# A change to a kernel

A Trainium2 kernel in raw Bass. Each change is traced through the code before it is run; then its result is given, and at the end why.

## The inputs

From the reference program:

~~~python
kernel_name = 'mk_adj_preln_d1_adj_64_7ad53e'
_drawn_inputs = setup_inputs
def setup_inputs(seed: int = 0):
    np.random.seed(seed)
    _w = jnp.asarray
    def _rec_inputs():
        import jax
        import jax.numpy as jnp
        _gk = jax.random.key(seed)
        x = -9.806e-05 + 1 * jax.random.normal(jax.random.fold_in(_gk, 1), (8192, 64), jnp.float32)
        _a = jax.random.bernoulli(jax.random.fold_in(_gk, 2), 0.000488281, (8192, 8192))
        _a = jnp.logical_or(_a, jnp.swapaxes(_a, -1, -2))
        _a = jnp.logical_or(_a, jnp.eye(8192, dtype=bool))
        adj = _a.astype(jnp.int32)
        return x, adj
    x, adj = _rec_inputs()
    def _L0_gnn_setup():
        import jax, jax.numpy as jnp
        import numpy as np
        ALPHA = 0.2
        NEG_BIG = -9000000000000000.0
        key = jax.random.key(seed)
        k1, k2, k3, k4, k5 = jax.random.split(key, 5)
        N, M, F_in, F_out = (8192, 8192, 64, 64)
        item_embs = jax.random.normal(k1, (N, F_in), dtype=jnp.float32)
        entity_embs = jax.random.normal(k2, (M, F_in), dtype=jnp.float32)
        adj = jax.random.randint(k3, (N, M), 0, 2, dtype=jnp.int32)
        W = jax.random.normal(k4, (F_in, F_out), dtype=jnp.float32)
        a = jax.random.normal(k5, (2 * F_out, 1), dtype=jnp.float32)
        return {'item_embs': item_embs, 'entity_embs': entity_embs, 'adj': adj, 'W': W, 'a': a}
    _L0_gnn_all = _L0_gnn_setup()
    _L0_gnn_in = {k: v for k, v in _L0_gnn_all.items() if k in ('entity_embs', 'W', 'a', )}
    del _L0_gnn_all
    return {
        "x": x,
        "adj": adj,
        "L0_gnn_entity_embs": _L0_gnn_in["entity_embs"],
        "L0_gnn_W": _L0_gnn_in["W"],
        "L0_gnn_a": _L0_gnn_in["a"],
    }
def setup_inputs(seed=0):
    import zlib
    import numpy as np
    out = dict(_drawn_inputs(seed))
    spreads = {}
    factors = {}
    for name, (base, spread) in spreads.items():
        noise = np.random.default_rng([zlib.crc32(name.encode()), seed]).standard_normal(out[name].shape)
        drawn = base * np.exp(spread * noise) if base else spread * noise
        out[name] = jnp.asarray(drawn.astype(out[name].dtype))
    for name, factor in factors.items():
        out[name] = (out[name] * factor).astype(out[name].dtype)
    return out
~~~

## The kernel

This version passes the check below. Parts that the changes do not touch are left out, as marked.

~~~python
import concourse.bass as bass
from concourse import mybir
from contextlib import ExitStack
def graph_attention_kernel(nc, x, adj, entity, W, a, out):
    F32, BF16, F8, I32 = mybir.dt.float32, mybir.dt.bfloat16, mybir.dt.float8e4, mybir.dt.int32
    U8 = mybir.dt.uint8
    ALU = mybir.AluOpType
    ACT = mybir.ActivationFunctionType
    AX = mybir.AxisListType
    P = nc.NUM_PARTITIONS
    N, F = x.shape
# ... lines 12 to 32 stand in the diff
    HUGE = 2.0 ** 40
    TINY = 1e-30
    EDGE_BYTE, BARE_BYTE = 184.0, 56.0
    SPREAD = 32.0
    PARTS = 4
    JP, TP = NJ // PARTS, NT // PARTS
    with ExitStack() as es:
        def sb(name, shape, dt=F32):
            return es.enter_context(nc.sbuf_tensor(name, shape, dt))
# ... lines 42 to 45 left out
        codes = sb("codes", [P, RING, GT, CH], F8)
# ... lines 47 to 49 left out
        ent = sb("ent", [P, NJ, FA])
        u_rows = sb("u_rows", [P, 2, GR])
        shifts = sb("shifts", [P, 2, GT, P], BF16)
        expo = sb("expo", [P, NZ, GR])
        weights = sb("weights", [P, NW, GR])
        sumsT = sb("sumsT", [P, GR])
        densT = sb("densT", [P, BANK])
        ones = sb("ones", [P, P])
        ident = sb("ident", [P, P])
# ... lines 59 to 63 left out
        wa_rows = sb("wa_rows", [P, 2, F])
# ... lines 65 to 67 left out
        v_cols = sb("v_cols", [P, NJ])
        u_cols = sb("u_cols", [P, NT])
        u_parts = sb("u_parts", [P, 3, NT], BF16)
        s1x08 = sb("s1x08", [P, NT])
        rstd = sb("rstd", [P, NT])
        shift = sb("shift", [P, NT])
        mean = sb("mean", [P, NT])
        var = sb("var", [P, NT])
        part_max = sb("part_max", [P, 2])
        top = sb("top", [1, 2])
        s2_scale = sb("s2_scale", [P, 1])
        s2_inv = sb("s2_inv", [P, 1])
        big = sb("big", [P, 1])
        chunk_max = sb("chunk_max", [P, 2, GT, NC])
        code_max = sb("code_max", [P, GT])
        row_max = sb("row_max", [P, GT])
        row_lin = sb("row_lin", [P, GT])
# ... lines 85 to 90 stand in the diff
        full_sums = sb("full_sums", [P, GT, FA])
        inv_den = sb("inv_den", [P, GT])
        x_tile = sb("x_tile", [P, GT, F])
        h_tile = sb("h_tile", [P, GT, F])
        neg_tile = sb("neg_tile", [P, GT, F])
        masked_ps = ps("masked_ps", [P, 2, GR])
        acc = ps("acc", [P, GR])
        dens = ps("dens", [P, BANK])
        aux = ps("aux", [P, BANK])
# ... lines 100 to 106 stand in the diff
        s2_top_ps, s1_top_ps = dens[:, 2 * P:2 * P + 1], dens[:, 3 * P:3 * P + 1]
        params_here = sem("params_here")
        ent_here = [sem(f"ent_here{k}") for k in range(PARTS)]
        x_all_here = [sem(f"x_all_here{k}") for k in range(PARTS)]
        adj_here = [sem(f"adj_here{k}") for k in range(NA)]
        x_here, stored = sem("x_here"), sem("stored")
        ident_step, ones_ready = sem("ident_step"), sem("ones_ready")
        wT_turned, wT_copied, wide_ready = sem("wT_turned"), sem("wT_copied"), sem("wide_ready")
        wa_done, wa_copied = sem("wa_done"), sem("wa_copied")
        s2_step, s2_max_turned, s2_max_spread = sem("s2_step"), sem("s2_max_turned"), sem("s2_max_spread")
        s1_step, s1_max_turned, s1_max_spread = sem("s1_step"), sem("s1_max_turned"), sem("s1_max_spread")
        s2_unit_ready, s2_done, s2_copied = sem("s2_unit_ready"), sem("s2_done"), sem("s2_copied")
        ent_sumT_done, ent_sumT_copied = sem("ent_sumT_done"), sem("ent_sumT_copied")
        ent_summed, ent_sum_copied = sem("ent_summed"), sem("ent_sum_copied")
        mean_ready, x_centred, squared = sem("mean_ready"), sem("x_centred"), sem("squared")
        part_step, ln_step, std_ready = sem("part_step"), sem("ln_step"), sem("std_ready")
        consts_ready = sem("consts_ready")
        coded, maxed, row_step, shifts_ready = sem("coded"), sem("maxed"), sem("row_step"), sem("shifts_ready")
        u_done, u_copied = sem("u_done"), sem("u_copied")
        masked, exponent_ready, weights_ready, summed = (sem("masked"), sem("exponent_ready"),
                                                         sem("weights_ready"), sem("summed"))
        sums_copied, sums_turned, turn_taken = sem("sums_copied"), sem("sums_turned"), sem("turn_taken")
        bare_ready, full_step, y_ready = sem("bare_ready"), sem("full_step"), sem("y_ready")
        h_step, res_step, res_ready, neg_ready, exp_ready = (sem("h_step"), sem("res_step"), sem("res_ready"),
                                                             sem("neg_ready"), sem("exp_ready"))
        out_step = sem("out_step")
# ... lines 133 to 142 stand in the diff
        def _(sp):
            sp.dma_start(w_sb[:, :], W[:, :]).then_inc(params_here, 16)
            for k in range(2):
                sp.dma_start(a_sb[:, k:k + 1], a[k * F:(k + 1) * F, :]).then_inc(params_here, 16)
            for k in range(PARTS):
# ... lines 148 to 160 stand in the diff
                             adj[t * P:(t + 1) * P, c * CH:(c + 1) * CH]).then_inc(adj_here[q % NA], 16)
        @block.gpsimd
        def _(pool):
            pool.memset(ent[:, :, F:FA], 1.0).then_inc(ones_ready, 1)
            pool.memset(ident[:, :], 0.0).then_inc(ident_step, 1)
            pool.wait_ge(ident_step, 1)
            pool.affine_select(out=ident[:, :], in_=ident[:, :], compare_op=ALU.not_equal, fill=1.0,
# ... lines 168 to 294 stand in the diff
        def _(dve):
            dve.wait_ge(params_here, 48)
            for k in range(2):
                dve.tensor_copy(a_wide[:, k, :], a_sb[:, k:k + 1].to_broadcast([F, P])).then_inc(wide_ready, 1)
# ... lines 299 to 301 left out
            dve.tensor_copy(wa_rows[:, :, :], wa_ps).then_inc(wa_copied, 1)
            dve.wait_ge(wa_copied, 1)
            for k in range(PARTS):
                part = slice(k * JP, (k + 1) * JP)
                dve.wait_ge(ent_here[k], 16)
                dve.tensor_tensor(ent_prod[:, part, :], ent[:, part, 0:F],
                                  wa_rows[:, 1:2, :].to_broadcast([P, JP, F]), ALU.mult).then_inc(s2_step, 1)
                dve.wait_ge(s2_step, 2 * k + 1)
                dve.tensor_reduce(s2_cols[:, part], ent_prod[:, part, :], AX.X, ALU.add).then_inc(s2_step, 1)
            dve.wait_ge(s2_step, 2 * PARTS)
            dve.scalar_tensor_tensor(out=s2_abs[:, :], in0=s2_cols[:, :], scalar=-1.0, in1=s2_cols[:, :],
                                     op0=ALU.mult, op1=ALU.max).then_inc(s2_step, 1)
            dve.wait_ge(s2_step, 2 * PARTS + 1)
            dve.tensor_reduce(part_max[:, 0:1], s2_abs[:, :], AX.X, ALU.max).then_inc(s2_step, 1)
            def centre(k):
                part = slice(k * TP, (k + 1) * TP)
                dve.wait_ge(mean_ready, k + 1)
# ... lines 319 to 328 stand in the diff
            dve.reciprocal(s2_inv[:, :], s2_scale[:, :]).then_inc(s2_step, 1)
# ... lines 330 to 351 stand in the diff
                dve.wait_ge(ln_step, 2)
                dve.scalar_tensor_tensor(out=shift[:, :], in0=mean[:, :], scalar=-1.0, in1=rstd[:, :],
                                         op0=ALU.mult, op1=ALU.mult).then_inc(ln_step, 1)
                dve.scalar_tensor_tensor(out=s1x08[:, :], in0=s1x08[:, :], scalar=1.0 - SLOPE, in1=rstd[:, :],
                                         op0=ALU.mult, op1=ALU.mult).then_inc(ln_step, 1)
                dve.wait_ge(ln_step, 4)
                dve.scalar_tensor_tensor(out=s2_abs[:, :], in0=s1x08[:, :], scalar=-1.0, in1=s1x08[:, :],
                                         op0=ALU.mult, op1=ALU.max).then_inc(ln_step, 1)
                dve.wait_ge(ln_step, 5)
                dve.tensor_reduce(part_max[:, 1:2], s2_abs[:, :], AX.X, ALU.max).then_inc(s1_step, 1)
            def first_top():
                dve.wait_ge(s1_max_turned, 1)
                dve.tensor_reduce(top[:, 1:2], s1_turned, AX.X, ALU.max).then_inc(s1_step, 1)
            def make_consts():
                dve.wait_ge(s1_max_spread, 1)
                dve.tensor_scalar(big[:, :], s2_scale[:, :], 1.75 * SPREAD, 64.0, ALU.mult,
                                  ALU.add).then_inc(s1_step, 1)
                dve.wait_ge(s1_step, 3)
                dve.scalar_tensor_tensor(out=big[:, :], in0=s1_top_ps, scalar=1.25 / (1.0 - SLOPE), in1=big[:, :],
                                         op0=ALU.mult, op1=ALU.add).then_inc(s1_step, 1)
                dve.wait_ge(s1_step, 4)
                dve.tensor_scalar(v_cols[:, :], s2_cols[:, :], SLOPE - 1.0, big[:, 0:1], ALU.mult,
                                  ALU.subtract).then_inc(consts_ready, 1)
                dve.tensor_scalar(u_cols[:, :], s1x08[:, :], big[:, 0:1], None, ALU.subtract).then_inc(s1_step, 1)
                for k in range(3):
                    dve.wait_ge(s1_step, 5 + 2 * k)
                    dve.tensor_copy(u_parts[:, k, :], u_cols[:, :]).then_inc(s1_step, 1)
                    if k < 2:
                        dve.wait_ge(s1_step, 6 + 2 * k)
                        dve.tensor_tensor(u_cols[:, :], u_cols[:, :], u_parts[:, k, :],
                                          ALU.subtract).then_inc(s1_step, 1)
            def take_max(q):
                g, c, k = chunk_of(q)
                dve.wait_ge(coded, q + 1)
                if g == 0 and k == 0:
                    dve.wait_ge(s2_copied, (c + 1) * CH // GR)
                if q >= 2:
                    dve.wait_ge(maxed, q - 1)
                dve.tensor_tensor_reduce(out=dump[:, q % 2, :], in0=s2_rows[:, c * CH:(c + 1) * CH],
                                         in1=codes[:, code_slot(g, c), k, :].bitcast(U8), scale=1.0, scalar=LOWEST,
# ... lines 392 to 481 stand in the diff
            divide(NG - 1)
        @block.tensor
        def _(pe):
            pe.wait_ge(params_here, 48)
            pe.wait_ge(ident_step, 2)
            pe.transpose(wT_ps, w_sb[:, :], ident[0:F, 0:F]).then_inc(wT_turned, 1)
            pe.wait_ge(wide_ready, 2)
            pe.wait_ge(wT_copied, 1)
# ... lines 490 to 507 stand in the diff
                if q >= 2:
                    pe.wait_ge(s2_copied, q - 1)
                for n in range(GT):
                    j = q * GT + n
                    last = pe.matmul(masked_ps[:, q % 2, n * P:(n + 1) * P],
# ... lines 513 to 518 stand in the diff
            pe.matmul(s1_top_ps, ones[0:1, :], top[:, 1:2], start=True, stop=True).then_inc(s1_max_spread, 1)
            def spread_u(g, h):
                if g == 0 and h == 0:
# ... lines 522 to 532 stand in the diff
                last.then_inc(u_done, 1)
            def mask_step(s):
                g, j = s // NJ, s % NJ
                c = j // JC
                if j == 0:
                    pe.wait_ge(shifts_ready, g + 1)
                if s == 0:
                    pe.wait_ge(s2_copied, M // GR)
# ... lines 541 to 580 stand in the diff
            for s in range(0, NS, 2):
                g, j = s // NJ, s % NJ
                for n in (s + 2, s + 3):
# ... lines 584 to 594 stand in the diff
    import numpy as _np
    import concourse.bacc as _bacc
    from concourse import mybir as _mybir
    from concourse.bass_utils import run_bass_kernel_spmd as _run
    nc = _bacc.Bacc("TRN2", target_bir_lowering=False, num_devices=1)
    arrays, args = {}, []
    for name in _INS:
        v = _np.ascontiguousarray(inputs[name])
        arrays[f"in_{name}"] = v
        args.append(nc.dram_tensor(f"in_{name}", v.shape, _mybir.dt.from_np(v.dtype), kind="ExternalInput").ap())
    args.append(nc.dram_tensor("out_0", inputs['x'].shape, _mybir.dt.float32, kind="ExternalOutput").ap())
# ... lines 606 to 608 left out
~~~

## The check

Each version is built for the chip and then run in the instruction-level simulator with its race detector on. The run must end, and the outputs must be finite and agree with the reference within bounds. A version can fail by a data race, a semaphore race, a deadlock, NaN or inf, wrong values, a read of memory that it has not written, or a refusal by the build. The simulator fills memory that was never written with NaN and refuses most reads of bytes that still belong to an earlier tile. The race detector takes semaphore waits and drains, with what follows from them, as order. Queue order serves between TensorE's matmuls and transposes, except in the row-tile case below; on another engine it does not order a compute instruction's write after an earlier compute instruction's read, whatever the distance. It also counts as data races, when nothing orders them, two engines on one PSUM bank and 32-partition quadrant, reads included; two matmuls from different row tiles of one tiling mode into one bank and quadrant; and two Pool instructions in which different Q7 cores both read or both write the same 16 partitions, the cores being counted from each operand's start partition. A wait on an engine's compute instruction covers its earlier compute instructions. Most reads of SBUF or PSUM bytes last written under another tensor's name are refused, padding included.

## Change 1, to the kernel above

~~~diff
--- before.py
+++ after.py
@@ -12,21 +12,21 @@
     M = entity.shape[0]
     NT, NJ = N // P, M // P
     FA = F + 1
-    GT = 8
+    SIZES = [4] + [8] * 7 + [4]
+    GT = max(SIZES)
     GR = GT * P
-    NG = NT // GT
+    NG = len(SIZES)
+    assert sum(SIZES) == NT
     CH = 2048
     NC = M // CH
     JC = CH // P
-    UPG = GT * NC
-    NQ = NG * UPG
+    NQ = NT * NC
     NS = NG * NJ
-    SPU = NJ // UPG
-    LAG = 1
+    LAG = 2
     RING = 6
     NA, NZ, NW = 2, 2, 4
     BANK = 512
-    HALVES = GR // BANK
+    FT = BANK // P
     SLOPE = 0.2
     EPS = 1e-5
     LOWEST, HIGHEST = -3.0e38, 3.0e38
@@ -85,6 +85,7 @@
         row_top = sb("row_top", [P, GT])
         row_shift = sb("row_shift", [P, GT])
         row_bare = sb("row_bare", [P, 2, GT])
+        den = sb("den", [P, GT])
         bare_sums = sb("bare_sums", [P, GT, FA])
         ent_sum = sb("ent_sum", [P, FA])
         ent_sumT = sb("ent_sumT", [FA, P])
@@ -100,7 +101,8 @@
         def scratch(k):
             return codes[:, 2 + k, :, :].bitcast(F32).rearrange("p a b -> p (a b)").rearrange(
                 "p (t f) -> p t f", f=F)
-        x_all, x_prod, x_sq, ent_prod = scratch(0), scratch(1), scratch(2), scratch(3)
+        ent_prod, x_all, x_prod = scratch(1), scratch(2), scratch(3)
+        x_sq = weights[:, :, :].rearrange("p a b -> p (a b)").rearrange("p (t f) -> p t f", f=F)
         wT_ps, wa_ps = aux[0:F, 0:F], aux[:, P:P + 2 * F].rearrange("p (k f) -> p k f", f=F)
         ent_sumT_ps, ent_sum_ps = aux[0:FA, 2 * P:3 * P], aux[:, 3 * P:3 * P + FA]
         s2_turned, s1_turned = dens[0:1, 0:P], dens[0:1, P:2 * P]
@@ -133,10 +135,42 @@
         block = es.enter_context(nc.Block())
         S2_STEPS = 2 * PARTS + 2
         ROW_STEPS = 6
-        FULL_STEPS = 4
-        ROUNDS = 3
+        HALVES = [n // FT for n in SIZES]
+        ROUNDS = [h + 1 for h in HALVES]
+        first_tile, first_half, first_round, first_full = ([0], [0], [0], [0])
+        for n, h in zip(SIZES, HALVES):
+            first_tile.append(first_tile[-1] + n)
+            first_half.append(first_half[-1] + h)
+            first_round.append(first_round[-1] + h + 1)
+            first_full.append(first_full[-1] + h + 2)
+        chunks = [(g, c, k) for g in range(NG) for c in range(NC) for k in range(SIZES[g])]
+        first_chunk = [NC * t for t in first_tile]
+        def steps_by(q):
+            if q < 0:
+                return 0
+            g = chunks[q][0]
+            return 0 if g == 0 else NJ * (g - 1) + max(0, (q + 1 - first_chunk[g]) * NJ // (NC * SIZES[g]) - LAG)
+        def width(g):
+            return SIZES[g] * P
+        def weight_slot(s):
+            g = s // NJ
+            h = s // NW % 2 if HALVES[g] == 1 else 0
+            return s % NW, slice(h * BANK, h * BANK + width(g))
+        summed_by, last_user = [], []
+        count, users = 0, {}
+        for s in range(NS):
+            halves = HALVES[s // NJ]
+            n, cols = weight_slot(s)
+            spots = [(n, b) for b in range(cols.start // BANK, cols.stop // BANK)]
+            last_user.append(max([users[b] for b in spots if b in users], default=None))
+            for b in spots:
+                users[b] = s
+            per = 2 if halves == 2 else 4
+            if s % per == 0:
+                count += 1
+            summed_by.append(count)
         def chunk_of(q):
-            return q // UPG, q % UPG // GT, q % GT
+            return chunks[q]
         def code_slot(g, c):
             return (NC * g + c) % RING
         @block.sync
@@ -148,13 +182,17 @@
                 sp.dma_start(ent[:, k * JP:(k + 1) * JP, 0:F],
                              entity[k * JP * P:(k + 1) * JP * P, :].rearrange("(c p) f -> p c f", p=P)
                              ).then_inc(ent_here[k], 16)
-            for k in range(PARTS):
+            def load_x(k):
                 sp.dma_start(x_all[:, k * TP:(k + 1) * TP, :],
                              x[k * TP * P:(k + 1) * TP * P, :].rearrange("(t p) f -> p t f", p=P)
                              ).then_inc(x_all_here[k], 16)
+            load_x(0)
             for q in range(NQ):
                 g, c, k = chunk_of(q)
-                t = g * GT + k
+                t = first_tile[g] + k
+                if q == NA:
+                    for n in range(1, PARTS):
+                        load_x(n)
                 if q >= NA:
                     sp.wait_ge(coded, q - NA + 1)
                 sp.dma_start(adj_buf[:, q % NA, :],
@@ -168,127 +206,151 @@
                                base=0, pattern=[[-1, P]], channel_multiplier=1).then_inc(ident_step, 1)
             pool.memset(ones[:, :], 1.0).then_inc(ones_ready, 1)
             def wide(ap, g):
-                return ap[:, g * GT:(g + 1) * GT].rearrange("p (t o) -> p t o", o=1).to_broadcast([P, GT, F])
+                return ap[:, first_tile[g]:first_tile[g + 1]].rearrange(
+                    "p (t o) -> p t o", o=1).to_broadcast([P, SIZES[g], F])
             pool.wait_ge(ent_sum_copied, 1)
             pool.wait_ge(ln_step, 5)
             for g in range(NG):
-                rows = x[g * GR:(g + 1) * GR, :].rearrange("(t p) f -> p t f", p=P)
+                n = SIZES[g]
+                rows = slice(first_tile[g] * P, first_tile[g + 1] * P)
+                h, neg, xs = h_tile[:, 0:n, :], neg_tile[:, 0:n, :], x_tile[:, 0:n, :]
                 if g > 0:
                     pool.wait_ge(res_step, 3 * g)
-                pool.dma_start(x_tile[:, :, :], rows).then_inc(x_here, 16)
+                pool.dma_start(xs, x[rows, :].rearrange("(t p) f -> p t f", p=P)).then_inc(x_here, 16)
                 pool.wait_ge(row_step, ROW_STEPS * (g + 1))
                 if g > 0:
-                    pool.wait_ge(turn_taken, ROUNDS * g)
-                pool.tensor_tensor(bare_sums[:, :, :],
-                                   ent_sum[:, :].rearrange("p (o f) -> p o f", o=1).to_broadcast([P, GT, FA]),
-                                   row_bare[:, g % 2, :].rearrange("p (t o) -> p t o", o=1
-                                                                   ).to_broadcast([P, GT, FA]),
+                    pool.wait_ge(turn_taken, first_round[g])
+                pool.tensor_tensor(bare_sums[:, 0:n, :],
+                                   ent_sum[:, :].rearrange("p (o f) -> p o f", o=1).to_broadcast([P, n, FA]),
+                                   row_bare[:, g % 2, 0:n].rearrange("p (t o) -> p t o", o=1
+                                                                   ).to_broadcast([P, n, FA]),
                                    ALU.mult).then_inc(bare_ready, 1)
                 pool.wait_ge(x_here, 16 * (g + 1))
                 if g > 0:
                     pool.wait_ge(stored, 16 * g)
-                pool.tensor_tensor(h_tile[:, :, :], x_tile[:, :, :], wide(rstd, g), ALU.mult).then_inc(h_step, 1)
+                pool.tensor_tensor(h, xs, wide(rstd, g), ALU.mult).then_inc(h_step, 1)
                 pool.wait_ge(h_step, 3 * g + 1)
-                pool.tensor_tensor(h_tile[:, :, :], h_tile[:, :, :], wide(shift, g), ALU.add).then_inc(h_step, 1)
+                pool.tensor_tensor(h, h, wide(shift, g), ALU.add).then_inc(h_step, 1)
                 pool.wait_ge(h_step, 3 * g + 2)
-                pool.tensor_scalar(h_tile[:, :, :], h_tile[:, :, :], HIGHEST, 0.0,
+                pool.tensor_scalar(h, h, HIGHEST, 0.0,
                                    ALU.min, ALU.max).then_inc(h_step, 1)
                 pool.wait_ge(h_step, 3 * g + 3)
                 pool.wait_ge(y_ready, g + 1)
-                pool.tensor_tensor(h_tile[:, :, :], h_tile[:, :, :], full_sums[:, :, 0:F],
+                pool.tensor_tensor(h, h, full_sums[:, 0:n, 0:F],
                                    ALU.add).then_inc(res_ready, 1)
                 pool.wait_ge(res_ready, g + 1)
                 pool.wait_ge(neg_ready, g + 1)
-                pool.tensor_scalar(h_tile[:, :, :], h_tile[:, :, :], HIGHEST, 0.0,
+                pool.tensor_scalar(h, h, HIGHEST, 0.0,
                                    ALU.min, ALU.max).then_inc(res_step, 1)
                 pool.wait_ge(res_step, 3 * g + 1)
-                pool.tensor_tensor(h_tile[:, :, :], h_tile[:, :, :], x_tile[:, :, :],
+                pool.tensor_tensor(h, h, xs,
                                    ALU.add).then_inc(res_step, 1)
                 pool.wait_ge(res_step, 3 * g + 2)
                 pool.wait_ge(exp_ready, g + 1)
-                pool.tensor_tensor(h_tile[:, :, :], h_tile[:, :, :], neg_tile[:, :, :],
+                pool.tensor_tensor(h, h, neg,
                                    ALU.add).then_inc(res_step, 1)
                 pool.wait_ge(res_step, 3 * g + 3)
-                pool.tensor_scalar(h_tile[:, :, :], h_tile[:, :, :], 1.0, -1.0,
+                pool.tensor_scalar(h, h, 1.0, -1.0,
                                    ALU.mult, ALU.add).then_inc(out_step, 1)
                 pool.wait_ge(out_step, g + 1)
-                pool.dma_start(out[g * GR:(g + 1) * GR, :].rearrange("(t p) f -> p t f", p=P),
-                               h_tile[:, :, :]).then_inc(stored, 16)
+                pool.dma_start(out[rows, :].rearrange("(t p) f -> p t f", p=P),
+                               h).then_inc(stored, 16)
             pool.wait_ge(stored, 16 * NG)
         @block.scalar
         def _(act):
             act.wait_ge(ident_step, 2)
             nc.scalar.activation(ident_bf[:, :], ident[:, :], ACT.Copy).then_inc(ident_step, 1)
-            for k in range(PARTS):
+            def make_means(k):
                 act.wait_ge(x_all_here[k], 16)
                 for n in range(k * TP, (k + 1) * TP):
                     last = nc.scalar.activation(x_prod[:, n, :], x_all[:, n, :], ACT.Copy, scale=1.0 / F,
                                                 accum_out=mean[:, n:n + 1])
                 last.then_inc(mean_ready, 1)
-            act.wait_ge(ent_sumT_done, 1)
-            nc.scalar.activation(ent_sumT[:, :], ent_sumT_ps, ACT.Copy).then_inc(ent_sumT_copied, 1)
-            for q in range(M // GR):
+            def copy_s2(q):
                 act.wait_ge(s2_done, q + 1)
                 nc.scalar.activation(s2_rows[:, q * GR:(q + 1) * GR], masked_ps[:, q % 2, :],
                                      ACT.Copy).then_inc(s2_copied, 1)
-            act.wait_ge(ent_summed, 1)
-            nc.scalar.activation(ent_sum[:, :], ent_sum_ps, ACT.Copy).then_inc(ent_sum_copied, 1)
-            for k in range(PARTS):
+            def make_squares(k):
                 act.wait_ge(x_centred, k + 1)
                 nc.scalar.activation(x_sq[:, k * TP:(k + 1) * TP, :], x_all[:, k * TP:(k + 1) * TP, :],
                                      ACT.Square).then_inc(squared, 1)
-            act.wait_ge(ln_step, 1)
-            nc.scalar.activation(rstd[:, :], var[:, :], ACT.Sqrt).then_inc(std_ready, 1)
+            def make_std():
+                act.wait_ge(ln_step, 1)
+                nc.scalar.activation(rstd[:, :], var[:, :], ACT.Sqrt).then_inc(std_ready, 1)
+            def copy_ent_sums():
+                act.wait_ge(ent_sumT_done, 1)
+                nc.scalar.activation(ent_sumT[:, :], ent_sumT_ps, ACT.Copy).then_inc(ent_sumT_copied, 1)
+                act.wait_ge(ent_summed, 1)
+                nc.scalar.activation(ent_sum[:, :], ent_sum_ps, ACT.Copy).then_inc(ent_sum_copied, 1)
             def make_code(q):
                 g, c, k = chunk_of(q)
                 act.wait_ge(adj_here[q % NA], 16 * (q // NA + 1))
                 old = NC * g + c - RING
                 if old >= 0:
                     act.wait_ge(masked, JC * (old + 1))
-                elif code_slot(g, c) >= 2:
+                elif code_slot(g, c) >= 3:
                     act.wait_ge(ln_step, 5)
                 nc.scalar.activation(codes[:, code_slot(g, c), k, :], adj_buf[:, q % NA, :], ACT.Sign,
                                      bias=1.0, scale=-2.0, saturate=False).then_inc(coded, 1)
             def make_weights(s):
+                n, cols = weight_slot(s)
                 act.wait_ge(exponent_ready, s + 1)
-                if s >= NW:
-                    act.wait_ge(summed, (s - NW) // 2 + 1)
-                nc.scalar.activation(weights[:, s % NW, :], expo[:, s % NZ, :], ACT.Exp,
+                if last_user[s] is not None:
+                    act.wait_ge(summed, summed_by[last_user[s]])
+                nc.scalar.activation(weights[:, n, cols], expo[:, s % NZ, 0:width(s // NJ)], ACT.Exp,
                                      bias=s2_cols[:, s % NJ:s % NJ + 1]).then_inc(weights_ready, 1)
             def copy_u(g, h):
-                act.wait_ge(u_done, HALVES * g + h + 1)
+                act.wait_ge(u_done, first_half[g] + h + 1)
                 nc.scalar.activation(u_rows[:, g % 2, h * BANK:(h + 1) * BANK], aux[:, :],
                                      ACT.Copy).then_inc(u_copied, 1)
             def copy_sums(g):
-                act.wait_ge(summed, NJ // 2 * (g + 1))
+                act.wait_ge(summed, summed_by[NJ * (g + 1) - 1])
                 if g > 0:
-                    act.wait_ge(sums_turned, ROUNDS * g)
-                nc.scalar.activation(sumsT[:, :], acc[:, :], ACT.Copy).then_inc(sums_copied, 1)
+                    act.wait_ge(sums_turned, first_round[g])
+                nc.scalar.activation(sumsT[:, 0:width(g)], acc[:, 0:width(g)], ACT.Copy).then_inc(sums_copied, 1)
                 nc.scalar.activation(densT[:, :], dens[:, :], ACT.Copy).then_inc(sums_copied, 1)
             def make_exp(g):
+                h, neg = h_tile[:, 0:SIZES[g], :], neg_tile[:, 0:SIZES[g], :]
                 act.wait_ge(res_ready, g + 1)
                 if g > 0:
                     act.wait_ge(res_step, 3 * g)
-                nc.scalar.activation(neg_tile[:, :, :], h_tile[:, :, :], ACT.Relu, scale=-1.0).then_inc(neg_ready, 1)
+                nc.scalar.activation(neg, h, ACT.Relu, scale=-1.0).then_inc(neg_ready, 1)
                 act.wait_ge(neg_ready, g + 1)
-                nc.scalar.activation(neg_tile[:, :, :], neg_tile[:, :, :], ACT.Exp, scale=-1.0).then_inc(exp_ready, 1)
+                nc.scalar.activation(neg, neg, ACT.Exp, scale=-1.0).then_inc(exp_ready, 1)
+            def later(s):
+                g, j = s // NJ, s % NJ
+                if g > 0 and j == 1:
+                    copy_sums(g - 1)
+                if g > 0 and j == 31:
+                    make_exp(g - 1)
+                if g + 1 < NG and j in (41, 45) and (j - 41) // 4 < HALVES[g + 1]:
+                    copy_u(g + 1, (j - 41) // 4)
+            make_means(0)
+            copy_s2(0)
+            copy_s2(1)
             make_code(0)
-            for q in range(NQ + UPG + LAG):
+            for q in range(NQ):
                 if q + 1 < NQ:
                     make_code(q + 1)
-                if q == UPG // 2:
-                    for h in range(HALVES):
+                if q < 3:
+                    copy_s2(2 * q + 2)
+                    copy_s2(2 * q + 3)
+                    make_means(q + 1)
+                if q == 4:
+                    for k in range(PARTS):
+                        make_squares(k)
+                if q == 5:
+                    make_std()
+                    copy_ent_sums()
+                if q == first_chunk[1] - 4:
+                    for h in range(HALVES[0]):
                         copy_u(0, h)
-                for s in range(SPU * (q - UPG - LAG), SPU * (q - UPG - LAG + 1)):
-                    if s >= 0:
-                        make_weights(s)
-                        g, j = s // NJ, s % NJ
-                        if g > 0 and j == 1:
-                            copy_sums(g - 1)
-                        if g > 0 and j == 31:
-                            make_exp(g - 1)
-                        if g + 1 < NG and j in (41, 45):
-                            copy_u(g + 1, (j - 41) // 4)
+                for s in range(steps_by(q - 1), steps_by(q)):
+                    make_weights(s)
+                    later(s)
+            for s in range(steps_by(NQ - 1), NS):
+                make_weights(s)
+                later(s)
             copy_sums(NG - 1)
             make_exp(NG - 1)
         @block.vector
@@ -319,10 +381,23 @@
                 dve.tensor_tensor(x_all[:, part, :], x_all[:, part, :],
                                   mean[:, part].rearrange("p (t o) -> p t o", o=1).to_broadcast([P, TP, F]),
                                   ALU.subtract).then_inc(x_centred, 1)
-            centre(0)
+            def project(k):
+                part = slice(k * TP, (k + 1) * TP)
+                dve.wait_ge(x_centred, k + 1)
+                dve.scalar_tensor_tensor(out=x_prod[:, part, :], in0=x_all[:, part, :], scalar=0.0,
+                                         in1=wa_rows[:, 0:1, :].to_broadcast([P, TP, F]),
+                                         op0=ALU.max, op1=ALU.mult).then_inc(part_step, 1)
+                dve.wait_ge(part_step, 2 * k + 1)
+                dve.tensor_reduce(s1x08[:, part], x_prod[:, part, :], AX.X, ALU.add).then_inc(part_step, 1)
+            def make_var():
+                for k in range(PARTS):
+                    part = slice(k * TP, (k + 1) * TP)
+                    dve.wait_ge(squared, k + 1)
+                    dve.tensor_reduce(var[:, part], x_sq[:, part, :], AX.X, ALU.add).then_inc(part_step, 1)
+                dve.wait_ge(part_step, 3 * PARTS)
+                dve.tensor_scalar(var[:, :], var[:, :], 1.0 / F, EPS, ALU.mult, ALU.add).then_inc(ln_step, 1)
             dve.wait_ge(s2_max_turned, 1)
             dve.tensor_reduce(top[:, 0:1], s2_turned, AX.X, ALU.max).then_inc(s2_step, 1)
-            centre(1)
             dve.wait_ge(s2_max_spread, 1)
             dve.tensor_scalar(s2_scale[:, :], s2_top_ps, TINY, 1.0 / SPREAD, ALU.max, ALU.mult).then_inc(s2_step, 1)
             dve.wait_ge(s2_step, S2_STEPS + 2)
@@ -330,22 +405,6 @@
             dve.wait_ge(s2_step, S2_STEPS + 3)
             dve.tensor_scalar(s2_unit[:, :], s2_cols[:, :], s2_inv[:, 0:1], None,
                               ALU.mult).then_inc(s2_unit_ready, 1)
-            centre(2)
-            centre(3)
-            for k in range(PARTS):
-                part = slice(k * TP, (k + 1) * TP)
-                dve.wait_ge(x_centred, k + 1)
-                dve.scalar_tensor_tensor(out=x_prod[:, part, :], in0=x_all[:, part, :], scalar=0.0,
-                                         in1=wa_rows[:, 0:1, :].to_broadcast([P, TP, F]),
-                                         op0=ALU.max, op1=ALU.mult).then_inc(part_step, 1)
-                dve.wait_ge(part_step, 2 * k + 1)
-                dve.tensor_reduce(s1x08[:, part], x_prod[:, part, :], AX.X, ALU.add).then_inc(part_step, 1)
-            for k in range(PARTS):
-                part = slice(k * TP, (k + 1) * TP)
-                dve.wait_ge(squared, k + 1)
-                dve.tensor_reduce(var[:, part], x_sq[:, part, :], AX.X, ALU.add).then_inc(part_step, 1)
-            dve.wait_ge(part_step, 3 * PARTS)
-            dve.tensor_scalar(var[:, :], var[:, :], 1.0 / F, EPS, ALU.mult, ALU.add).then_inc(ln_step, 1)
             def finish_stats():
                 dve.wait_ge(std_ready, 1)
                 dve.reciprocal(rstd[:, :], rstd[:, :]).then_inc(ln_step, 1)
@@ -392,90 +451,106 @@
                                          op0=ALU.add, op1=ALU.max,
                                          accum_out=chunk_max[:, g % 2, k, c:c + 1]).then_inc(maxed, 1)
             def make_shifts(g):
-                done = ROW_STEPS * g
-                tiles = slice(g * GT, (g + 1) * GT)
-                dve.wait_ge(maxed, UPG * (g + 1))
-                dve.tensor_reduce(code_max[:, :], chunk_max[:, g % 2, :, :], AX.X, ALU.max).then_inc(row_step, 1)
+                done, n = ROW_STEPS * g, SIZES[g]
+                tiles = slice(first_tile[g], first_tile[g + 1])
+                dve.wait_ge(maxed, first_chunk[g + 1])
+                dve.tensor_reduce(code_max[:, 0:n], chunk_max[:, g % 2, 0:n, :], AX.X, ALU.max).then_inc(row_step, 1)
                 dve.wait_ge(row_step, done + 1)
-                dve.tensor_scalar(row_max[:, :], code_max[:, :], -EDGE_BYTE, s2_scale[:, 0:1], ALU.add,
+                dve.tensor_scalar(row_max[:, 0:n], code_max[:, 0:n], -EDGE_BYTE, s2_scale[:, 0:1], ALU.add,
                                   ALU.mult).then_inc(row_step, 1)
-                dve.tensor_scalar(row_bare[:, g % 2, :], code_max[:, :], (EDGE_BYTE + BARE_BYTE) / 2, HUGE, ALU.is_le,
-                                  ALU.mult).then_inc(row_step, 1)
+                dve.tensor_scalar(row_bare[:, g % 2, 0:n], code_max[:, 0:n], (EDGE_BYTE + BARE_BYTE) / 2, HUGE,
+                                  ALU.is_le, ALU.mult).then_inc(row_step, 1)
                 dve.wait_ge(row_step, done + 3)
-                dve.tensor_tensor(row_lin[:, :], row_max[:, :], s1x08[:, tiles], ALU.add).then_inc(row_step, 1)
+                dve.tensor_tensor(row_lin[:, 0:n], row_max[:, 0:n], s1x08[:, tiles], ALU.add).then_inc(row_step, 1)
                 dve.wait_ge(row_step, done + 4)
-                dve.scalar_tensor_tensor(out=row_top[:, :], in0=row_max[:, :], scalar=SLOPE, in1=row_lin[:, :],
+                dve.scalar_tensor_tensor(out=row_top[:, 0:n], in0=row_max[:, 0:n], scalar=SLOPE, in1=row_lin[:, 0:n],
                                          op0=ALU.mult, op1=ALU.max).then_inc(row_step, 1)
                 dve.wait_ge(row_step, done + 5)
-                dve.tensor_scalar(row_shift[:, :], row_top[:, :], big[:, 0:1], None,
+                dve.tensor_scalar(row_shift[:, 0:n], row_top[:, 0:n], big[:, 0:1], None,
                                   ALU.subtract).then_inc(row_step, 1)
                 dve.wait_ge(row_step, done + 6)
-                dve.tensor_tensor(shifts[:, g % 2, :, :],
-                                  ident[:, :].rearrange("p (o f) -> p o f", o=1).to_broadcast([P, GT, P]),
-                                  row_shift[:, :].rearrange("p (t o) -> p t o", o=1).to_broadcast([P, GT, P]),
+                dve.tensor_tensor(shifts[:, g % 2, 0:n, :],
+                                  ident[:, :].rearrange("p (o f) -> p o f", o=1).to_broadcast([P, n, P]),
+                                  row_shift[:, 0:n].rearrange("p (t o) -> p t o", o=1).to_broadcast([P, n, P]),
                                   ALU.mult).then_inc(shifts_ready, 1)
             def make_exponent(s):
                 g, j = s // NJ, s % NJ
+                w = width(g)
                 dve.wait_ge(masked, s + 1)
                 if j == 0:
-                    dve.wait_ge(u_copied, HALVES * (g + 1))
+                    dve.wait_ge(u_copied, first_half[g + 1])
                 if s >= NZ:
                     dve.wait_ge(weights_ready, s - NZ + 1)
-                dve.scalar_tensor_tensor(out=expo[:, s % NZ, :], in0=u_rows[:, g % 2, :],
-                                         scalar=v_cols[:, j:j + 1], in1=masked_ps[:, s % 2, :],
+                dve.scalar_tensor_tensor(out=expo[:, s % NZ, 0:w], in0=u_rows[:, g % 2, 0:w],
+                                         scalar=v_cols[:, j:j + 1], in1=masked_ps[:, s % 2, 0:w],
                                          op0=ALU.max, op1=ALU.add).then_inc(exponent_ready, 1)
             def add_bare(g, r):
-                tiles = slice(r * GT // 2, (r + 1) * GT // 2)
+                tiles = slice(r * FT, (r + 1) * FT)
                 turned = aux[:, :].rearrange("p (t f) -> p t f", f=P)
-                dve.wait_ge(sums_turned, ROUNDS * g + r + 1)
+                dve.wait_ge(sums_turned, first_round[g] + r + 1)
                 dve.wait_ge(bare_ready, g + 1)
                 if g > 0:
                     dve.wait_ge(res_ready, g)
                 dve.tensor_tensor(full_sums[:, tiles, 0:F], turned[:, :, 0:F], bare_sums[:, tiles, 0:F],
                                   ALU.add).then_inc(full_step, 1)
-                dve.wait_ge(full_step, FULL_STEPS * g + r + 1)
+                dve.wait_ge(full_step, first_full[g] + r + 1)
                 dve.tensor_tensor(full_sums[:, tiles, 0:F], turned[:, :, F:2 * F], full_sums[:, tiles, 0:F],
                                   ALU.add).then_inc(turn_taken, 1)
             def add_dens(g):
-                dve.wait_ge(sums_turned, ROUNDS * (g + 1))
-                turned = aux[:, :].rearrange("p (t h k f) -> p h t k f", h=HALVES, k=2, f=32)
-                by_half = [x[:, :, F:FA].rearrange("p (h t) o -> p h (t o)", h=HALVES)
-                           for x in (bare_sums, full_sums)]
-                dve.tensor_tensor(by_half[1], turned[:, :, :, 0, 0], by_half[0], ALU.add).then_inc(full_step, 1)
-                dve.wait_ge(full_step, FULL_STEPS * g + 3)
-                dve.tensor_tensor(by_half[1], turned[:, :, :, 1, 0], by_half[1], ALU.add).then_inc(turn_taken, 1)
+                n, halves = SIZES[g], HALVES[g]
+                dve.wait_ge(sums_turned, first_round[g + 1])
+                if g > 0:
+                    dve.wait_ge(y_ready, g)
+                parts = aux[:, :].rearrange("p (t h k f) -> p h t k f", h=halves, k=4 // halves, f=32)[:, :, :, :, 0]
+                dve.tensor_reduce(den[:, 0:n].rearrange("p (h t) -> p h t", h=halves), parts, AX.X,
+                                  ALU.add).then_inc(turn_taken, 1)
+                dve.wait_ge(turn_taken, first_round[g + 1])
+                dve.tensor_tensor(den[:, 0:n], den[:, 0:n], bare_sums[:, 0:n, F:FA].rearrange("p t o -> p (t o)"),
+                                  ALU.add).then_inc(full_step, 1)
             def invert(g):
-                dve.wait_ge(turn_taken, ROUNDS * (g + 1))
-                dve.reciprocal(inv_den[:, :], full_sums[:, :, F:FA].rearrange("p t o -> p (t o)")
-                               ).then_inc(full_step, 1)
+                dve.wait_ge(full_step, first_full[g] + HALVES[g] + 1)
+                dve.reciprocal(inv_den[:, 0:SIZES[g]], den[:, 0:SIZES[g]]).then_inc(full_step, 1)
             def divide(g):
-                dve.wait_ge(full_step, FULL_STEPS * g + 4)
-                dve.tensor_tensor(full_sums[:, :, 0:F], full_sums[:, :, 0:F],
-                                  inv_den[:, :].rearrange("p (t o) -> p t o", o=1).to_broadcast([P, GT, F]),
+                n = SIZES[g]
+                dve.wait_ge(full_step, first_full[g + 1])
+                dve.wait_ge(turn_taken, first_round[g + 1])
+                dve.tensor_tensor(full_sums[:, 0:n, 0:F], full_sums[:, 0:n, 0:F],
+                                  inv_den[:, 0:n].rearrange("p (t o) -> p t o", o=1).to_broadcast([P, n, F]),
                                   ALU.mult).then_inc(y_ready, 1)
-            for q in range(NQ + UPG + LAG):
-                if q < NQ:
-                    take_max(q)
-                    if q == 0:
-                        finish_stats()
-                    if q == 2:
-                        first_top()
-                    if q == 4:
-                        make_consts()
-                    if q % UPG == UPG - 1:
-                        make_shifts(q // UPG)
-                for s in range(SPU * (q - UPG - LAG), SPU * (q - UPG - LAG + 1)):
-                    if s >= 0:
-                        make_exponent(s)
-                        g, j = s // NJ, s % NJ
-                        if g > 0 and j in (13, 17):
-                            add_bare(g - 1, (j - 13) // 4)
-                        if g > 0 and j == 21:
-                            add_dens(g - 1)
-                        if g > 0 and j == 23:
-                            invert(g - 1)
-                            divide(g - 1)
-            for r in range(HALVES):
+            def later(s):
+                g, j = s // NJ - 1, s % NJ
+                if g < 0:
+                    return
+                for r in range(HALVES[g]):
+                    if j == 13 + 4 * r:
+                        add_bare(g, r)
+                if j == 13 + 4 * HALVES[g]:
+                    add_dens(g)
+                if j == 15 + 4 * HALVES[g]:
+                    invert(g)
+                    divide(g)
+            for q in range(NQ):
+                take_max(q)
+                if q < PARTS:
+                    centre(q)
+                    project(q)
+                if q == PARTS + 1:
+                    make_var()
+                if q == PARTS + 2:
+                    finish_stats()
+                if q == PARTS + 4:
+                    first_top()
+                if q == PARTS + 6:
+                    make_consts()
+                if q + 1 in first_chunk:
+                    make_shifts(chunks[q][0])
+                for s in range(steps_by(q - 1), steps_by(q)):
+                    make_exponent(s)
+                    later(s)
+            for s in range(steps_by(NQ - 1), NS):
+                make_exponent(s)
+                later(s)
+            for r in range(HALVES[NG - 1]):
                 add_bare(NG - 1, r)
             add_dens(NG - 1)
             invert(NG - 1)
@@ -490,18 +565,10 @@
             for k in range(2):
                 pe.matmul(wa_ps[:, k, :], a_wide[:, k, :], wT_sb[:, :], start=True, stop=True).then_inc(wa_done, 1)
             pe.wait_ge(wa_copied, 1)
-            pe.wait_ge(ones_ready, 2)
-            for g in range(NJ):
-                if g % JP == 0:
-                    pe.wait_ge(ent_here[g // JP], 16)
-                last = pe.matmul(ent_sumT_ps, ent[:, g, :], ones[:, :], start=(g == 0), stop=(g == NJ - 1))
-            last.then_inc(ent_sumT_done, 1)
             pe.wait_ge(s2_step, S2_STEPS)
             pe.transpose(s2_turned, part_max[:, 0:1], ident[:, :]).then_inc(s2_max_turned, 1)
             pe.wait_ge(s2_step, S2_STEPS + 1)
             pe.matmul(s2_top_ps, ones[0:1, :], top[:, 0:1], start=True, stop=True).then_inc(s2_max_spread, 1)
-            pe.wait_ge(ent_sumT_copied, 1)
-            pe.transpose(ent_sum_ps, ent_sumT[:, :], ident[0:FA, 0:FA]).then_inc(ent_summed, 1)
             pe.wait_ge(ident_step, 3)
             pe.wait_ge(s2_unit_ready, 1)
             for q in range(M // GR):
@@ -513,6 +580,14 @@
                                      s2_unit[:, j:j + 1].to_broadcast([P, P]), ident_bf[:, :],
                                      start=True, stop=True)
                 last.then_inc(s2_done, 1)
+            pe.wait_ge(ones_ready, 2)
+            for g in range(NJ):
+                if g % JP == 0:
+                    pe.wait_ge(ent_here[g // JP], 16)
+                last = pe.matmul(ent_sumT_ps, ent[:, g, :], ones[:, :], start=(g == 0), stop=(g == NJ - 1))
+            last.then_inc(ent_sumT_done, 1)
+            pe.wait_ge(ent_sumT_copied, 1)
+            pe.transpose(ent_sum_ps, ent_sumT[:, :], ident[0:FA, 0:FA]).then_inc(ent_summed, 1)
             pe.wait_ge(s1_step, 1)
             pe.transpose(s1_turned, part_max[:, 1:2], ident[:, :]).then_inc(s1_max_turned, 1)
             pe.wait_ge(s1_step, 2)
@@ -522,11 +597,11 @@
                     pe.wait_ge(s1_step, 10)
                     pe.wait_ge(ent_sum_copied, 1)
                 if g > 1 and h == 0:
-                    pe.wait_ge(turn_taken, ROUNDS * (g - 1))
+                    pe.wait_ge(turn_taken, first_round[g - 1])
                 if g + h > 0:
-                    pe.wait_ge(u_copied, HALVES * g + h)
-                for n in range(BANK // P):
-                    t = g * GT + h * (BANK // P) + n
+                    pe.wait_ge(u_copied, first_half[g] + h)
+                for n in range(FT):
+                    t = first_tile[g] + h * FT + n
                     for k in range(3):
                         last = pe.matmul(aux[:, n * P:(n + 1) * P], u_parts[:, k, t:t + 1].to_broadcast([P, P]),
                                          ident_bf[:, :], start=(k == 0), stop=(k == 2))
@@ -541,40 +616,48 @@
                 if s >= 2:
                     pe.wait_ge(exponent_ready, s - 1)
                 cols = slice((j % JC) * P, (j % JC + 1) * P)
-                for k in range(GT):
+                for k in range(SIZES[g]):
                     last = pe.matmul(masked_ps[:, s % 2, k * P:(k + 1) * P], codes[:, code_slot(g, c), k, cols],
                                      shifts[:, g % 2, k, :], start=True, stop=True)
                 last.then_inc(masked, 1)
             def sum_pair(s):
                 g, j = s // NJ, s % NJ
+                halves = HALVES[g]
                 pe.wait_ge(weights_ready, s + 2)
                 if s == 0:
                     pe.wait_ge(s1_step, 4)
                 if j == 0 and g > 0:
                     pe.wait_ge(sums_copied, 2 * g)
-                for h in range(HALVES):
+                for h in range(halves):
                     for odd in range(2):
+                        n, cols = weight_slot(s + odd)
                         pe.matmul(acc[odd * F:(odd + 1) * F, h * BANK:(h + 1) * BANK], ent[:, j + odd, 0:F],
-                                  weights[:, (s + odd) % NW, h * BANK:(h + 1) * BANK],
+                                  weights[:, n, cols.start + h * BANK:cols.start + (h + 1) * BANK],
                                   start=(j == 0), stop=(j == NJ - 2))
-                for h in range(HALVES):
-                    for odd in range(2):
-                        last = pe.matmul(dens[(2 * h + odd) * 32:(2 * h + odd + 1) * 32, :], ones[:, 0:32],
-                                         weights[:, (s + odd) % NW, h * BANK:(h + 1) * BANK],
-                                         start=(j == 0), stop=(j == NJ - 2))
+                if halves == 2:
+                    quads = [(s + odd, h) for h in range(2) for odd in range(2)]
+                elif j % 4 == 2:
+                    quads = [(s - 2 + k, 0) for k in range(4)]
+                else:
+                    return
+                for k, (b, h) in enumerate(quads):
+                    n, cols = weight_slot(b)
+                    last = pe.matmul(dens[32 * k:32 * (k + 1), :], ones[:, 0:32],
+                                     weights[:, n, cols.start + h * BANK:cols.start + (h + 1) * BANK],
+                                     start=(j < 4 // halves), stop=(j == NJ - 2))
                 last.then_inc(summed, 1)
             def turn_sums(g, r):
-                pe.wait_ge(sums_copied, 2 * g + (1 if r < HALVES else 2))
+                pe.wait_ge(sums_copied, 2 * g + (1 if r < HALVES[g] else 2))
                 if r == 0:
-                    pe.wait_ge(u_copied, HALVES * min(g + 2, NG))
+                    pe.wait_ge(u_copied, first_half[min(g + 2, NG)])
                 else:
-                    pe.wait_ge(turn_taken, ROUNDS * g + r)
-                for k in range(BANK // P):
-                    src = sumsT[:, r * BANK + k * P:r * BANK + (k + 1) * P] if r < HALVES else \
+                    pe.wait_ge(turn_taken, first_round[g] + r)
+                for k in range(FT):
+                    src = sumsT[:, r * BANK + k * P:r * BANK + (k + 1) * P] if r < HALVES[g] else \
                         densT[:, k * P:(k + 1) * P]
                     last = pe.transpose(aux[:, k * P:(k + 1) * P], src, ident[:, :])
                 last.then_inc(sums_turned, 1)
-            for h in range(HALVES):
+            for h in range(HALVES[0]):
                 spread_u(0, h)
             mask_step(0)
             mask_step(1)
@@ -584,11 +667,11 @@
                     if n < NS:
                         mask_step(n)
                 sum_pair(s)
-                if g > 0 and j in (8, 12, 16):
+                if g > 0 and j in (8, 12, 16) and (j - 8) // 4 < ROUNDS[g - 1]:
                     turn_sums(g - 1, (j - 8) // 4)
-                if g + 1 < NG and j in (36, 40):
+                if g + 1 < NG and j in (36, 40) and (j - 36) // 4 < HALVES[g + 1]:
                     spread_u(g + 1, (j - 36) // 4)
-            for r in range(ROUNDS):
+            for r in range(ROUNDS[NG - 1]):
                 turn_sums(NG - 1, r)
 _INS = ['x', 'adj', 'L0_gnn_entity_embs', 'L0_gnn_W', 'L0_gnn_a']
 def kernel(**inputs):
~~~

### Trace

1. The hunks in order.
 - Constants: `SIZES = [4] + [8] * 7 + [4]`, NG=9, NQ=256, NS=576, LAG=2, FT=4.
 - `den` added; `x_all` and `x_prod` move to codes slots 4 and 5, `ent_prod` to slot 3, `x_sq` to `weights`.
 - Prefix tables, `steps_by`, `weight_slot`, `summed_by` and `last_user` added.
 - SP: x parts 1 to 3 load at q==2.
 - Pool: widths per group, waits through `first_round`.
 - ACT: prologue interleaved with codes; `weights` waits by last user.
 - DVE: `project` and `make_var` spread over q; `add_dens` through `tensor_reduce` into `den`.
 - PE: the `ent_sumT` block, with `pe.wait_ge(ones_ready, 2)`, moves below the s2 spread; `dens` uses four quadrants for narrow groups; counts through tables.

2. Scratch. A codes slot is 8*2048 = 16384 bytes, or 64*64 fp32, so each view fits. Is a slot coded while scratch lives there? Group 0 writes slots 0 to 3 and group 1 starts at 4, 5. `elif code_slot(g, c) >= 3` waits `ln_step` 5, which follows the last reads of `ent_prod`, `x_all` and `x_prod`. `x_sq` fills all of `weights` (4*1024 fp32). `make_weights(0)` waits `exponent_ready` 1, issued by DVE after `make_var`. Closed.

3. Prologue progress. ACT at q=0,1,2 copies s2 up to count 8 and makes means 1 to 3. DVE centres and projects at q=0..3. ACT's `make_squares` at q=4 needs `x_centred` 4, met at DVE q=3 with coded 4. `part_step` is 8 after the projections and 12 after `make_var`, which matches `3 * PARTS`. `make_std` at ACT q=5 needs `ln_step` 1 from DVE q=5, whose take_max needs coded 6, already issued by `make_code(5)`. No cycle. `copy_ent_sums` needs the PE block, which follows s2_done 8, fed by the s2 copies up to q=1.

4. Step schedule. `first_chunk` is 0, 16, 48, ..., 240, 256. `steps_by(47)` = 62, `steps_by(48)` = 64, `steps_by(240)` = 450. Step 64 needs `shifts_ready` 2, made at q=47. Does the codes ring block? `make_code` for g, c needs masked 64(g-1)+16c-16. In an 8-tile group PE can reach at least 64(g-1)+16c-2, and in the last group 448+16c-4. Both suffice.

5. Weight slots. In group 0, s=60 uses slot 0 half 1 and s=56 half 0. s=64 takes both, last user 60, `summed_by` 16. The quad of 60..63 signals at j=62 after weights_ready 64, which does not depend on weight 64. At s=520 the last user is 512, whose quad ends at step 515. `start=(j < 4 // halves)` gives j=0 for wide groups and j=2 for narrow; j=62 stops both. The `dens` quads lie at partitions 32k, in separate quadrants.

6. Turned sums. Wide groups have 3 rounds and 4 full steps, narrow ones 2 and 3. `add_dens` with halves=1 reads columns t*128+k*32, k=0..3; with halves=2, t*128+h*64+k*32. Both match the `dens` placement. Could Pool overwrite `bare_sums` after `turn_taken` while the `full_step` add still reads it? Pool has by then waited `y_ready` g for the previous group, and `divide` follows that add through `full_step`. Closed. `den` and `inv_den` reuse is covered by `dve.wait_ge(y_ready, g)`.

7. `aux` handover. `spread_u(g+1)` waits `turn_taken` first_round[g], and the `tensor_reduce` carrying the last `turn_taken` is also the last `aux` read. `turn_sums` r=0 waits `first_half[min(g+2, NG)]`, 16 at the end. Closed.

8. The moved PE block and its wait. Pool writes `pool.memset(ones[:, :], 1.0).then_inc(ones_ready, 1)`, the second `ones_ready` increment, after both `ident_step` increments. Before the change PE waited `ones_ready` 2 ahead of everything that reads `ones`. Now the order is:
 - `pe.wait_ge(s2_step, S2_STEPS)`, transpose;
 - `pe.wait_ge(s2_step, S2_STEPS + 1)`;
 - `pe.matmul(s2_top_ps, ones[0:1, :], top[:, 0:1], ...)`;
 - the eight s2 rows;
 - only then `pe.wait_ge(ones_ready, 2)`.
 The matmul reads partition 0 of `ones`. Does another wait order it after the memset?

9. PE's earlier waits are `params_here` 48 (DMA), `ident_step` 2, `wide_ready`, `wT_copied`, `wa_copied` and `s2_step`. `ident_step` 2 is raised by Pool's `affine_select`, issued before the ones memset, so it covers nothing later. The others come from DVE. DVE's printed waits up to that point are `params_here`, `wa_copied`, `ent_here`, `s2_step` and `s2_max_turned`; none comes from Pool. Lines 299 to 301 are left out, but they stand between the wide copies and `wa_copied`, where the W transpose copy and the `wa_done` wait belong; nothing printed puts a Pool wait there. The `ent` loads on SP wait for no Pool semaphore in the printed lines. Pool raises nothing else before `ent_sum_copied`, which is later still. No path from the memset to this read remains.

10. Would timing hide it? The memset probably finishes long before DVE reduces all of `ent_prod`, so values would likely be right and no NaN read. The race detector takes waits as order, not time. The Trainium skill's overview says the engines run in parallel and synchronise only through semaphores, so Pool's memset and PE's read are unordered. The same semaphore guards the later `ent_sumT` matmuls correctly, and later `ones` reads follow that wait.

11. Weighing. The ring, weight slots, rounds and the `dens` regrouping hold. One fault is certain on every schedule: PE reads `ones[0:1, :]` in the `s2_top_ps` matmul with no wait after Pool's memset, since `pe.wait_ge(ones_ready, 2)` moved below it with the `ent_sumT` block. It sits early in the run. The forecast is a data race on SBUF tensor `ones`.

Verdict before the run: it fails with a data race (chance of passing: 5 in 100).

### Result

The version failed with a data race.

~~~text
RaceCondition: Single-core race (core 0)
READ(ones) without proper synchronization with prior op WRITE(ones) which is Pool instruction #9, but this READ is only synchronized with Pool instructions through #8.
Prior Instruction I-581 :  PL Memset out=[dt.float32@ones_set:[[128, 128], [1, 128]]] mode=Const constant=1065353216  update:S[ones_ready]++1
Current Instruction I-6433 :  PE Matmult wait:S[s2_step]>=11 out=[dt.float32@dens_set+256:[[512, 128], [1, 1]]] in=[dt.float32@top_set:[[2, 1], [1, 1]], dt.float32@ones_set:[[128, 1], [1, 128]]] start_tensor_calc=True stop_tensor_calc=True tile_size=(32, 128) tile_position=(0, 0)  update:S[s2_max_spread]++1
~~~

## Trying a fix

Step 8, with step 9's search, found it. `Matmult` I-6433 is the `s2_top_ps` matmul, waiting `s2_step` >= 11; its `ones` read is covered through Pool #8, not memset #9. The moved `ones_ready` wait must precede this first `ones` reader, and there also covers later ones.

~~~diff
--- before.py
+++ after.py
@@ -566,4 +566,5 @@
                 pe.matmul(wa_ps[:, k, :], a_wide[:, k, :], wT_sb[:, :], start=True, stop=True).then_inc(wa_done, 1)
             pe.wait_ge(wa_copied, 1)
+            pe.wait_ge(ones_ready, 2)
             pe.wait_ge(s2_step, S2_STEPS)
             pe.transpose(s2_turned, part_max[:, 0:1], ident[:, :]).then_inc(s2_max_turned, 1)
@@ -581,5 +582,4 @@
                                      start=True, stop=True)
                 last.then_inc(s2_done, 1)
-            pe.wait_ge(ones_ready, 2)
             for g in range(NJ):
                 if g % JP == 0:
~~~

The matmul now follows both Pool memsets counted by `ones_ready`, and so do the moved `ent_sumT_ps` block and every later `ones` read. Pool reaches both increments without waiting for PE, so no cycle arises, and no count changes. The remaining risk is a second fault hidden by this early stop, in the weight slots, the narrow-group `dens` quadrants or the turned sums; recounting those found none. Chance of passing: 87 in 100.

The patched version passed the check.

The run confirms that the earlier `ones_ready` wait closes the race and that the simulator finds no further fault; the patched version was not run on a chip. The patch cures the fault. It also holds the `s2_turned` transpose, which reads `ident` and not `ones`, for the memset. Change 1's block order is otherwise kept. No other printed place needs mending.

## Why change 1 failed

The rule is in the check's text: the race detector takes waits and drains, with what follows from them, as order, and elapsed time is not among them. Before the change, `pe.wait_ge(ones_ready, 2)` stood ahead of every PE read of `ones`. The Trainium skill's overview calls unsynced access to the same memory a real hazard, so a chip gives no guarantee either. Actual harm on a chip was not tried.

The trace in hindsight. The forecast was right. Step 8 decided it by listing PE's new order, and step 9 by ruling out PE's other waits. Step 9's "The others come from DVE" rests partly on left-out lines, since the producer of `wT_copied` is not printed; the message bears out that no path from the memset reaches the matmul. Step 10's timing remark is a guess, not run. The pass of the patched version settles the doubts of steps 2 to 7 for the simulator only: scratch reuse, the prologue, the codes ring, weight slots, `den` and `aux`.

To carry over. When a block is moved down an engine's queue together with its wait, list every instruction it now passes and check whether any of them relied on that wait for memory that another engine or a DMA writes, or reads before it is overwritten.
